# Graph network over 3125 nodes with normalisation, sparsification and neighbour aggregation

A Trainium2 kernel in raw Bass, and a series of changes to it. Each change is traced through the code, then its result is given.

The kernel turns 50000 edges into a count matrix, tile by tile, with 25 tiles of 125 nodes. In the branch `total > E - 1`, DVE writes one-hot sets into `hots` (`quick_hots`), PE multiplies them into PSUM (`fill`), ACT copies the banks into two alternating slabs (`quick_copy`), PE transposes the slabs, and DVE copies the result into `ct`. The branch `total < E` fills the same slabs from windows of 25 nodes instead of 5, with loops whose trips come from `table`. Between the fills, PE also transposes and broadcasts statistics for scaling (`bounds_t`, `bounds_row`, `scales_b`) and one dense product per tile (`own_product`). Semaphores such as `win_hot`, `win_done`, `win_read`, `slab_ready` and `tr_free` order the engines, and the later layers use `ct` for the aggregations.

## The inputs

The reference program's inputs, by name, type and shape:

~~~text
x: float32 [3125, 256]
src: int32 [50000]
dst: int32 [50000]
L0_gnn_W0: float32 [256, 512]
L0_gnn_b0: float32 [256]
L0_gnn_W1: float32 [256, 512]
L0_gnn_b1: float32 [256]
L1_gnn_W_self: float32 [256, 256]
L1_gnn_W_neigh: float32 [256, 256]
~~~

## The kernel

This version passes the check below. Parts that the changes do not touch are left out, as marked.

~~~python
from contextlib import ExitStack
import concourse.bass as bass
from concourse import mybir
N, E, F = 3125, 50000, 256
P = 125
NT = N // P
CH = E // P
PARTS = ((0, 112), (112, P))
BOTH = 16 * len(PARTS)
SLAB = N + 3
G = 4
W = 25
WT = P // W
NW = N // W
QW = 5
QKEY = NT * QW
QN = N // QW
QG = QN // P
QJ = 2
QS = 128
SETS = [(0, 8), (8, 16), (16, 25)]
BW = 4
FILLS = 7
SHIFTS = [64, 32, 16, 8]
XC = [0, 9, 17, 25]
PACK = 128
KEY = NT * W
B0W = 13
EQ, EG = 4, CH // 4
YS = 2.0 ** 10
NSC = 8
NST = 12
PC = P + 1
REG = NT * PC
HELD = 8
CR = 6
ZG = 5
MAXK = 32
EPS = 1e-5
NEG = -3.0e38
ROUND = 12582912.0
TG = [7, 6, 6, 6]
TG0 = [0, 7, 13, 19]
DG = [(0, 9), (9, 17), (17, 25)]
F32, F16, I32 = mybir.dt.float32, mybir.dt.float16, mybir.dt.int32
ALU = mybir.AluOpType
ACT = mybir.ActivationFunctionType
X = mybir.AxisListType.X
ds = bass.ds
def gnn(nc, x, src, dst, w0, b0, w1, b1, wself, wneigh, out):
    ctx = ExitStack()
    with ctx:
        sem_names = set()
        def sem(name):
            assert name not in sem_names
            sem_names.add(name)
            return ctx.enter_context(nc.semaphore(name))
        class Arena:
            def __init__(self, at, end):
                self.at, self.end = (at + 31) // 32 * 32, end
            def __call__(self, name, shape, dt):
# ... lines 62 to 65 left out
                self.at += (size + 31) // 32 * 32
                assert self.at <= self.end, (name, self.at, self.end)
                return t
        keep = Arena((nc.sbuf_base + 31) // 32 * 32, nc.sbuf_usable_end)
        ct_at = keep.at
        ct = keep("ct", [P, NT, NT, PC], F16)
        region = [ct[:, b].rearrange("p t c -> p (t c)") for b in range(NT)]
# ... lines 73 to 77 left out
        rdeg = [keep(f"rdeg{l}", [P, NT], F32) for l in range(2)]
        rdeg_dst = keep("rdeg_dst", [P, NT], F32)
        deg_part = keep("deg_part", [P, NT, len(DG)], F32)
        epsb = keep("epsb", [P, 1], F32)
        epsy = keep("epsy", [P, 1], F32)
        xs32 = xs[:, :, :].bitcast(F32)
        shared_at = keep.at
        bld = Arena(shared_at, nc.sbuf_usable_end)
        slab = [bld(f"slab{i}", [P, SLAB], F16) for i in range(2)]
        slab3 = [t[:, 0:N].rearrange("p (b d) -> p b d", d=P) for t in slab]
        hots_at = bld.at
        hots = [bld(f"hots{i}", [QS, hi - lo, 2, 128], F16) for i, (lo, hi) in enumerate(SETS)]
        jobs = bld("jobs", [QS, QN, 2, 2], F16)
        iota128 = bld("iota128", [QS, 128], F16)
        matched = bld("matched", [1, 1], I32)
        general = Arena(hots_at, hots_at + 2 * NT * 256)
        key_hot = [general(f"key_hot{k}", [P, KEY], F16) for k in range(G)]
        src_hot = [general(f"src_hot{k}", [P, 128], F16) for k in range(G)]
        iota16 = general("iota16", [P, KEY], F16)
        key_t = general("key_t", [P, CH + G], F32)
        srcp_t = general("srcp_t", [P, CH + G], F32)
        woff = general("woff", [P, NW], F32)
        table = general("table", [1, 2, 128], I32)
        w0_parts = bld("w0_parts", [128, 2, 2, 2 * F], F16)
        x_t16 = bld("x_t16", [128, 4, 128], F16)
        xscaled = bld("xscaled", [P, F], F32)
        xparts = [bld(f"xparts{i}", [P, 2 * F], F16) for i in range(2)]
        own = bld("own", [P, 2, 2 * F], F32)
        held = [Arena(ct_at + (b * REG + HELD * PC) * 2, ct_at + (b + 1) * REG * 2) for b in range(19, NT)]
        w_t = [held[l]("w_t%d" % l, [128, 4, F], F32) for l in range(2)]
        ws_nat = held[2]("ws_nat", [128, 2, F], F32)
        wn_nat = held[2]("wn_nat", [128, 2, F], F32)
        w_parts = [held[3 + l]("w_parts%d" % l, [128, 2, 2, 2 * F], F16) for l in range(2)]
        w_scaled = held[5]("w_scaled", [128, 2, 2 * F], F32)
        pre = Arena(ct_at, ct_at + (19 * REG + HELD * PC) * 2)
        edges_i = pre("edges_i", [EG, 2, EQ, P], I32)
        edges_f = pre("edges_f", [EG, 2, EQ, P], F32)
# ... lines 115 to 168 left out
        own_st = lay("own_st", [P, F], F32)
        tree_at = lay.at
        tree = lay("tree", [P, 5 * PC], F32)
        tree2 = lay("tree2", [P, 2 * PC], F32)
# ... lines 173 to 180 left out
        zt = a1[:, :, :].bitcast(F32)
        parts = [xs, a1]
        res = Arena(tree_at, tree_at + 8 * 7 * PC)
        x_in = [res(f"x_in{i}", [P, F], F32) for i in range(2)]
        topk = Arena(ct_at, ct_at + 2 * REG)
        hn = [topk(f"hn{i}", [P, F], F32) for i in range(2)]
        work = [topk(f"work{i}", [P, F], F32) for i in range(2)]
        z_st = [topk(f"z_st{i}", [P, F], F32) for i in range(2)]
        c_dram = nc.dram_tensor("c_dram", (NT, P, N), F16).ap()
        wparts_dram = nc.dram_tensor("wparts_dram", (2, 128, 8 * F), F16).ap()
        own_dram = nc.dram_tensor("own_dram", (NT, P, F), F32).ap()
        own1_dram = nc.dram_tensor("own1_dram", (NT, P, F), F32).ap()
        z_dram = nc.dram_tensor("z_dram", (NT, P, F), F32).ap()
        x_t = x.rearrange("(t p) f -> t p f", p=P)
        out_t = out.rearrange("(t p) f -> t p f", p=P)
        bank = [ctx.enter_context(nc.psum_tensor(f"bank{i}", [128, 512], F32)) for i in range(8)]
        tr16 = [bank[4 + i][:, :].bitcast(F16).rearrange("p (k c) -> p k c", c=128) for i in range(2)]
        tp = [bank[i][:, 0:4 * P].rearrange("p (c n) -> p c n", c=4) for i in (5, 6, 7)]
        agg, dense = bank[0:3], bank[3:5]
        out3 = [bank[i] for i in (7, 2, 0, 1, 5, 6, 3, 4)]
        const_ready = sem("const_ready")
        src_loaded, dst_loaded = sem("src_loaded"), sem("dst_loaded")
        x_loaded, w_loaded, wn_loaded, b_loaded = sem("x_loaded"), sem("w_loaded"), sem("wn_loaded"), sem("b_loaded")
        edge_keys, win_lims, lims_rows = sem("edge_keys"), sem("win_lims"), sem("lims_rows")
        keys_t, lims_b, rows_t = sem("keys_t"), sem("lims_b"), sem("rows_t")
        diag_ready = sem("diag_ready")
        wt_psum, wt_copied = sem("wt_psum"), sem("wt_copied")
        stat_ready, stat_psum, stat_red, stat_row = sem("stat_ready"), sem("stat_psum"), sem("stat_red"), sem("stat_row")
        scale_row, scale_psum, scale_ready = sem("scale_row"), sem("scale_psum"), sem("scale_ready")
        table_ready, act_sums = sem("table_ready"), sem("act_sums")
        before_ready, firsts_b, pick_ready, picked = sem("before_ready"), sem("firsts_b"), sem("pick_ready"), sem("picked")
# ... lines 212 to 215 left out
        unscale_ready = sem("unscale_ready")
        win_hot, win_done, win_read = sem("win_hot"), sem("win_done"), sem("win_read")
        slab_ready, tr_zeroed, eye_added, deg_summed = sem("slab_ready"), sem("tr_zeroed"), sem("eye_added"), sem("deg_summed")
        tr_cleared = sem("tr_cleared")
        hot_ready, jobs_done = sem("hot_ready"), sem("jobs_done")
# ... lines 221 to 244 left out
        def home(T):
            return (T + 1) % NT
        block = ctx.enter_context(nc.Block())
        @block.sync
        def _(sp):
# ... lines 250 to 253 left out
            for lo, hi in PARTS:
                sp.dma_start(xs32[lo:hi, :, :], x.rearrange("(t p) f -> p t f", p=P)[lo:hi]).then_inc(x_loaded, 16)
            sp.dma_start(wn_nat[:, :, :], wneigh.rearrange("(h p) k -> p h k", p=128)).then_inc(wn_loaded, 16)
            sp.dma_start(ws_nat[:, :, :], wself.rearrange("(h p) k -> p h k", p=128)).then_inc(ws_loaded, 16)
            sp.dma_start(bcol[:, :], b0.rearrange("(h p) -> p h", p=128),
                         allow_slow_non_contiguous=True).then_inc(b_loaded, 16)
            def store_slab(t):
                sp.wait_ge(slab_ready, t + 1)
                for lo, hi in PARTS:
                    sp.dma_start(c_dram[t, lo:hi, :], slab[t % 2][lo:hi, 0:N]).then_inc(slab_stored[t % 2], 16)
            def store_own(t):
                sp.wait_ge(own_copied, t + 2)
                sp.dma_start(own_dram[t], own[:, t % 2, 0:F]).then_inc(own_stored[t % 2], 16)
# ... lines 267 to 284 left out
            def load_w(l):
                sp.dma_start(w_lay[:, :, :, :].rearrange("p h q f -> p (h q f)"), wparts_dram[l]).then_inc(w_in[l], 16)
            def load_bias(l, b):
                sp.dma_start(bias_sb[:, :], b.rearrange("(o f) -> o f", o=1).broadcast_to([P, F])
                             ).then_inc(bias_loaded[l], 16)
# ... lines 290 to 296 left out
            def store_own1(T):
                sp.wait_ge(own1_copied, T + 1)
                sp.dma_start(own1_dram[T], own_st[:, :]).then_inc(own1_stored, 16)
# ... lines 300 to 308 left out
            def load_x(T):
                if T > 1:
                    sp.wait_ge(x_read, T - 1)
                sp.dma_start(x_in[T % 2][:, :], x_t[T]).then_inc(x_in_loaded[T % 2], 16)
            def load_c(T):
                if T >= CR:
                    sp.wait_ge(c_loaded[T % CR], BOTH * (T // CR))
                for lo, hi in PARTS:
                    sp.dma_start(region[home(T)][lo:hi, 0:N], c_dram[T, lo:hi, :]).then_inc(c_loaded[T % CR], 16)
            def store_z(T):
                sp.wait_ge(z_copied, T + 1)
                sp.dma_start(z_dram[T], z_st[T % 2][:, :]).then_inc(z_stored[T % 2], 16)
# ... lines 321 to 343 left out
            def load_z(g):
                sp.dma_start(zt[:, g * ZG:(g + 1) * ZG, :], z_dram[g * ZG:(g + 1) * ZG].rearrange("t p f -> p t f")
                             ).then_inc(z_loaded[g], 16)
# ... lines 347 to 356 left out
        def _(pool):
# ... lines 358 to 401 left out
            def step(ins):
                steps[0] += 1
                ins.then_inc(pool_step, 1)
                pool.wait_ge(pool_step, steps[0])
# ... lines 406 to 418 left out
            def split_x(t):
                if t > 1:
                    pool.wait_ge(own_tp, t - 1)
                split(xparts[t % 2][:, 0:F], xparts[t % 2][:, F:2 * F], xscaled[:, :], xs32[:, t, :],
                      scales[0:P, 0:1].broadcast_to([P, F]), x_split, t + 1)
# ... lines 424 to 450 left out
            def add_bias(k):
                pool.wait_ge(own_loaded[k % 2], 16 * (k // 2 + 1))
                nc.gpsimd.tensor_tensor(own_in[k % 2][:, :], own_in[k % 2][:, :], bias_sb[:, :], ALU.add).then_inc(own_biased, 1)
# ... lines 454 to 474 left out
            def y_low(T):
                pool.wait_ge(y_high, T + 1)
                out = part[T % 2]
                nc.gpsimd.tensor_tensor(out[:, F:2 * F], t2[(NT + T) % 2][:, :], out[:, 0:F], ALU.subtract).then_inc(y_ready, 1)
            def sp_low(T):
                pool.wait_ge(sp_high, T + 1)
                nc.gpsimd.tensor_tensor(xs[:, T, F:2 * F], work[T % 2][:, :], xs[:, T, 0:F], ALU.subtract).then_inc(sp_ready, 1)
# ... lines 482 to 491 left out
        NCONST = 23
        @block.vector
        def _(dve):
            done = [0]
            def step(ins):
                done[0] += 1
                ins.then_inc(dve_step, 1)
                dve.wait_ge(dve_step, done[0])
            v = nc.vector
            def whole_part(j, size, step):
                step(v.tensor_scalar(hi_f[:, j], edges_f[:, j], 1.0 / size, 0.5 / size - 0.5, ALU.mult, ALU.add))
                step(v.tensor_scalar(hi_f[:, j], hi_f[:, j], ROUND, -ROUND, ALU.add, ALU.add))
            def floats(j):
                v.tensor_copy(edges_f[:, j], edges_i[:, j]).then_inc(edges_ready, 1)
                dve.wait_ge(edges_ready, 2 - j)
            def coded(w, step):
                step(v.scalar_tensor_tensor(key[:, :, :], hi_f[:, 1], float(NT * w - w), edges_f[:, 1], ALU.mult, ALU.add))
                step(v.scalar_tensor_tensor(srcp[:, :, :], hi_f[:, 0], -float(P), edges_f[:, 0], ALU.mult, ALU.add))
                step(v.scalar_tensor_tensor(key[:, :, :], hi_f[:, 0], float(w), key[:, :, :], ALU.mult, ALU.add))
# ... lines 511 to 535 left out
            def wide(m, n):
                return m.rearrange("p (g o) -> p g o", o=1).broadcast_to([P, QG, n])
# ... lines 538 to 556 left out
            v.tensor_reduce(hits[:, :], row_key[:, :, :].rearrange("p g s -> p (g s)"), X, ALU.add).then_inc(count_ready, 1)
            def job_out(seg, bank_, at, w0_, w1_):
                n = w1_ - w0_
                v.tensor_scalar(jobs[:, w0_:w1_, seg, :],
                                bank_[:, at:at + n].rearrange("p (w o) -> p w o", o=1).broadcast_to([QS, n, 2]),
                                -1.0, float(QKEY), ALU.max, ALU.min).then_inc(cols_copied, 1)
            dve.wait_ge(cols_t, 2)
            job_out(1, bank[4], 0, 0, 4 * P)
# ... lines 565 to 567 left out
            def general_table():
                count = [0]
                def step(ins):
                    count[0] += 1
                    ins.then_inc(slow_step, 1)
                    dve.wait_ge(slow_step, count[0])
# ... lines 574 to 578 left out
                for j in range(2):
                    for g in range(EQ):
                        last = v.tensor_scalar(wdiag[:, j, g, :], identf[0:EG, 0:EG], wlim[:, j, g:g + 1], None, ALU.mult)
                last.then_inc(diag_ready, 1)
                dve.wait_ge(keys_t, 1)
                step(v.memset(key_t[:, CH:CH + G], -1.0))
# ... lines 585 to 606 left out
            def bound_parts():
                dve.wait_ge(stat_ready, 3)
                v.tensor_reduce(stat[0:P, 0:1], xmax[:, 0:3], X, ALU.max).then_inc(stat_ready, 1)
                dve.wait_ge(b_loaded, 16)
                v.tensor_reduce(stat[:, 3:5], bcol[:, :].rearrange("p (h o) -> p h o", o=1), X, ALU.max,
                                apply_absolute_value=True).then_inc(stat_ready, 1)
                dve.wait_ge(wn_loaded, 16)
                v.tensor_reduce(stat[:, 5:7], wn_nat[:, :, :], X, ALU.max, apply_absolute_value=True
                                ).then_inc(stat_ready, 1)
                dve.wait_ge(eye_added, 2)
                v.tensor_reduce(stat[:, 7:9], ws_nat[:, :, :], X, ALU.max, apply_absolute_value=True
                                ).then_inc(stat_ready, 1)
            def bound_rows():
                dve.wait_ge(stat_psum, 1)
                v.tensor_reduce(stat_r[:, 0:1], bank[6][0:NST, 0:128], X, ALU.max).then_inc(stat_red, 1)
                v.tensor_reduce(stat_r[:, 1:2], bank[6][0:NST, 0:128], X, ALU.add).then_inc(stat_red, 1)
            def bounds():
                count = [0]
                def step(ins):
                    count[0] += 1
                    ins.then_inc(bound_step, 1)
                    dve.wait_ge(bound_step, count[0])
                dve.wait_ge(stat_row, 1)
                step(v.tensor_copy(sv[:, :, :], bank[6][0:1, 0:2 * NST].rearrange("p (a b) -> p a b", a=2)))
                for at, a, b in ((0, 0, 0), (3, 1, 2), (4, 10, 11), (5, 7, 8), (6, 5, 6)):
                    v.tensor_tensor(bound[:, at:at + 1], sv[:, 0, a:a + 1], sv[:, 0, b:b + 1], ALU.max).then_inc(bound_step, 1)
                    count[0] += 1
                step(v.tensor_tensor(sw[:, 1:2], sv[:, 0, 3:4], sv[:, 0, 4:5], ALU.max))
                step(v.tensor_tensor(sw[:, 2:3], bound[:, 0:1], bound[:, 3:4], ALU.mult))
                step(v.tensor_tensor(bound[:, 1:2], sw[:, 2:3], sw[:, 1:2], ALU.add))
                step(v.tensor_tensor(bound[:, 7:8], bound[:, 1:2], bound[:, 4:5], ALU.mult))
                step(v.tensor_tensor(sw[:, 3:4], sv[:, 1, 5:6], sv[:, 1, 6:7], ALU.add))
                step(v.tensor_scalar(bound[:, 2:3], sw[:, 3:4], 1.01 * F ** 0.5, None, ALU.mult))
                step(v.tensor_scalar(bound[:, 5:6], bound[:, 5:6], 1.0, None, ALU.add))
                step(v.tensor_scalar(bound2[:, :], bound[:, :], 1e-20, None, ALU.max))
                step(v.tensor_scalar(svi[:, 0:NSC], bound2[:, :].bitcast(I32), 0x7F800000, None, ALU.bitwise_and))
                step(v.tensor_scalar(sbits[:, 0:NSC], svi[:, 0:NSC], -1.0, float(268 << 23), ALU.mult, ALU.add))
                step(v.tensor_copy(srow[:, 0:NSC], sbits[:, 0:NSC].bitcast(F32)))
                v.tensor_scalar(srow[:, NSC:2 * NSC], svi[:, 0:NSC].bitcast(F32), 2.0 ** -14, None, ALU.mult).then_inc(scale_row, 1)
            def scales_out():
                for b in (bank[4], bank[5]):
                    v.memset(b[:, :], 0.0).then_inc(tr_cleared, 1)
                dve.wait_ge(scale_psum, 1)
                v.tensor_copy(scales[:, :], bank[6][:, 32:32 + 2 * NSC]).then_inc(scale_ready, 1)
                dve.wait_ge(scale_ready, 1)
                v.tensor_tensor(unscale[:, 0:2], scales[:, NSC:NSC + 2], scales[:, NSC + 3:NSC + 5], ALU.mult
                                ).then_inc(unscale_ready, 1)
                v.tensor_scalar(unscale[:, 2:4], scales[:, NSC + 5:NSC + 7], 1.0 / YS, None, ALU.mult
                                ).then_inc(unscale_ready, 1)
                dve.wait_ge(unscale_ready, 2)
                for at, a, b in ((4, 0, 1), (5, 1, 7), (6, 3, 2)):
                    v.tensor_tensor(unscale[:, at:at + 1], unscale[:, a:a + 1], scales[:, b:b + 1], ALU.mult
                                    ).then_inc(unscale_ready, 1)
            def quick_hots(t, k):
                lo, hi = SETS[k]
                n = 2 * (hi - lo)
                if t:
                    dve.wait_ge(win_done, FILLS * (t - 1) + (2, 4, FILLS)[k])
                iota = iota128[:, :].rearrange("p (o a d) -> p o a d", o=1, d=2).broadcast_to([QS, n, 64, 2])
                job = jobs[:, NT * t + lo:NT * t + hi].rearrange("p w g (o d) -> p (w g) o d", o=1).broadcast_to([QS, n, 64, 2])
                v.tensor_tensor(hots[k][:, :, :, :].rearrange("p w g (a d) -> p (w g) a d", d=2), iota, job, ALU.is_equal
                                ).then_inc(win_hot, 1)
            def tr_copy(t, g):
                dve.wait_ge(tr_done, 4 * t + g + 1)
                v.tensor_copy(ct[:, TG0[g]:TG0[g] + TG[g], t, :], tr16[g % 2][0:P, 0:TG[g], 0:PC]).then_inc(tr_free, 1)
            def general_hots(w):
                first = dve.value_load(table[0:1, 0, ds(w, 1)], min_val=0, max_val=CH)
                g0 = dve.value_load(table[0:1, 1, ds(w, 1)], min_val=0, max_val=NW * CH)
                g1 = dve.value_load(table[0:1, 1, ds(w + 1, 1)], min_val=0, max_val=NW * CH)
                off = woff[:, ds(w, 1)]
                with dve.Fori(g0, g1) as j:
                    chunk = nc.s_assert_within((j - g0) * G + first, 0, CH,
                                               skip_runtime_bounds_check_because="groups cover whole chunks up to the padding")
                    for k in range(G):
                        dve.wait_ge(jobs_done, j * G + k + 1)
                        v.tensor_scalar(src_hot[k][:, 0:P], iota16[0:P, 0:P], srcp_t[:, ds(chunk + k, 1)], None,
                                        ALU.is_equal)
                        v.tensor_scalar(key_hot[k][:, :], iota16[0:P, :], off, key_t[:, ds(chunk + k, 1)], ALU.add,
                                        ALU.is_equal).then_inc(hot_ready, 1)
            dve.wait_ge(matched_ready, 1)
            dve.wait_ge(cols_copied, 4)
            total = dve.value_load(matched[0:1, 0:1], min_val=0, max_val=E)
            with dve.If(total > E - 1):
                for k in range(3):
                    quick_hots(0, k)
                bound_parts()
                quick_hots(1, 0)
                bound_rows()
                quick_hots(1, 1)
                bounds()
                scales_out()
                quick_hots(1, 2)
                for t in range(1, NT):
                    tr_copy(t - 1, 0)
                    if t + 1 < NT:
                        quick_hots(t + 1, 0)
                    tr_copy(t - 1, 1)
                    if t + 1 < NT:
                        quick_hots(t + 1, 1)
                    tr_copy(t - 1, 2)
                    tr_copy(t - 1, 3)
                    if t + 1 < NT:
                        quick_hots(t + 1, 2)
                for g in range(4):
                    tr_copy(NT - 1, g)
            with dve.If(total < E):
                general_table()
                bound_parts()
                bound_rows()
                bounds()
                scales_out()
                with dve.Fori(0, NW) as w:
                    general_hots(w)
            dve.wait_ge(tr_free, 4 * NT + 2)
            dve.wait_ge(slab_stored[0], BOTH * 13)
            dve.wait_ge(slab_stored[1], BOTH * 12)
            dve.wait_ge(own_stored[0], 16 * 14)
            dve.wait_ge(own_stored[1], 16 * 13)
            dve.wait_ge(own_done, NT)
            dve.wait_ge(a0_split, NT + 2)
            def noted(ins):
                done[0] += 1
                ins.then_inc(dve_step, 1)
                return done[0]
# ... lines 731 to 753 left out
            def second_half(l, T):
                k = l * NT + T
                v.scalar_tensor_tensor(t2[k % 2][:, :], agg[k % 3][0:P, F:2 * F], rdeg[l][:, T:T + 1], t2[k % 2][:, :],
                                       ALU.mult, ALU.add).then_inc(t2_ready, 1)
            def a1_low(T):
                dve.wait_ge(a1_hi, T + 1)
                v.scalar_tensor_tensor(a1[:, T, F:2 * F], dense[T % 2][0:P, F:2 * F], unscale[0:P, 5:6], a1[:, T, 0:F],
                                       ALU.mult, ALU.subtract).then_inc(a1_lo, 1)
# ... lines 762 to 776 left out
            a1_low(NT - 1)
            dve.wait_ge(deg_summed, NT * len(DG))
            step(v.tensor_reduce(rdeg_dst[:, :], deg_part[:, :, :], X, ALU.add))
            step(v.tensor_scalar(rdeg_dst[:, :], rdeg_dst[:, :], 1.0, None, ALU.max))
# ... lines 781 to 791 left out
            def replace(T, r):
                b = T % 2
                dve.wait_ge(dve_step, found[T])
                replaced[T] = noted(v.match_replace(work[b][:, :], m8[b][:, :], (work if r else hn)[b][:, :], NEG))
            def keep_largest(T):
                b = T % 2
                dve.wait_ge(dve_step, replaced[T])
                v.scalar_tensor_tensor(work[b][:, :], work[b][:, :], NEG, hn[b][:, :], ALU.is_equal, ALU.mult
                                       ).then_inc(sparse_ready, 1)
# ... lines 801 to 852 left out
        def _(act):
# ... lines 854 to 873 left out
            for l in range(2):
                for h in range(2):
                    act.wait_ge(wt_psum, 2 * l + h + 1)
                    b = bank[6 + h]
                    a.activation(w_t[l][:, :, h * 128:(h + 1) * 128],
                                 b[:, :].rearrange("p (c o) -> p c o", c=4), ACT.Copy).then_inc(wt_copied, 1)
            def job_out(seg, bank_, at, w0_, w1_):
                n = w1_ - w0_
                a.activation(jobs[:, w0_:w1_, seg, :],
                             bank_[:, at:at + n].rearrange("p (w o) -> p w o", o=1).broadcast_to([QS, n, 2]), ACT.Copy
                             ).then_inc(cols_copied, 1)
# ... lines 885 to 888 left out
            job_out(0, bank[5], 0, 4 * P, QN)
            def win_copy(t, par, u):
                w = t * WT + u
                g1 = act.value_load(table[0:1, 1, ds(w + 1, 1)], min_val=0, max_val=NW * CH)
                act.wait_ge(jobs_done, g1 * G + G)
                if u == 0:
                    act.wait_ge(slab_stored[par], (t if par == 0 else t - 1) * (BOTH // 2))
                q = (par + u) % 2
                out0 = slab3[par][:, 0:B0W, u * W:(u + 1) * W]
                out1 = slab3[par][:, B0W:NT, u * W:(u + 1) * W]
                a.activation(out0, bank[2 * q][0:P, 0:B0W * W].rearrange("p (b d) -> p b d", d=W), ACT.Copy)
                a.activation(out1, bank[2 * q + 1][0:P, 0:(NT - B0W) * W].rearrange("p (b d) -> p b d", d=W),
                             ACT.Copy).then_inc(win_free, 1)
                if u == WT - 1:
                    act.wait_ge(win_free, w + 3)
                    act.sem_inc(slab_ready, 1)
            def quick_copy(t, f):
                act.wait_ge(win_done, FILLS * t + f + 1)
                if f == 0 and t > 1:
                    act.wait_ge(slab_stored[t % 2], BOTH * (t // 2))
                n = min(BW, NT - BW * f)
                a.activation(slab3[t % 2][:, :, f * BW * QW:(f * BW + n) * QW].rearrange("p b (w d) -> p b w d", d=QW),
                             bank[(FILLS * t + f) % 4][0:P, 0:n * QKEY].rearrange("p (w b d) -> p b w d", b=NT, d=QW),
                             ACT.Copy).then_inc(slab_ready if f == FILLS - 1 else win_read, 1)
            def tr_copy(t, g):
                act.wait_ge(tr_done, 4 * t + g + 1)
                a.activation(ct[:, TG0[g]:TG0[g] + TG[g], ds(t, 1), :].rearrange("p b o s -> p (b o) s"),
                             tr16[g % 2][0:P, 0:TG[g], 0:PC], ACT.Copy).then_inc(tr_free, 1)
            def own_t(t):
                act.wait_ge(own_tp, t + 1)
                a.activation(x_t16[:, :, 0:P], tp[2], ACT.Copy).then_inc(own_tcopied, 1)
            def own_copy(t, par, m):
                act.wait_ge(own_done, t + 1)
                act.wait_ge(own_stored[par], 16 * m + 16)
                act.wait_ge(a0_split, t + 1)
                a.activation(own[:, par, :], bank[6][0:P, :], ACT.Copy, scale=unscale[0:P, 4:5]).then_inc(own_copied, 1)
            def ready_for_own():
                act.wait_ge(unscale_ready, 5)
                act.sem_inc(own_copied, 1)
                for i in range(2):
                    act.sem_inc(own_stored[i], 16)
            def quick_copies():
                for f in range(FILLS):
                    quick_copy(0, f)
                ready_for_own()
# ... lines 934 to 970 left out
            def tr_out(i):
                act.wait_ge(tp_done, i + 1)
                if i > 1:
                    act.wait_ge(mm_done, i - 1)
                a.activation(tr_sb[i % 2][:, :, 0:P], tp[i % 2], ACT.Copy).then_inc(tp_copied, 1)
            def part_free(i):
                if i > 1:
                    act.wait_ge(tp_done, i - 1)
            def h_high(T):
                act.wait_ge(t2_ready, T + 1)
                part_free(T)
                a.activation(part[T % 2][:, 0:F], t2[T % 2][:, :], ACT.Relu).then_inc(hi_ready, 1)
            def own1_out(T):
                act.wait_ge(mm_done, T + 1)
# ... lines 985 to 989 left out
            def degree(T, k):
                lo, hi = DG[k]
                if T or k:
                    act.wait_ge(deg_summed, len(DG) * T + k)
                a.activation(unread[:, 0:(hi - lo) * P].rearrange("p (b s) -> p b s", s=P), ct[:, lo:hi, T, 0:P], ACT.Copy, accum_out=deg_part[:, T, k:k + 1]).then_inc(deg_summed, 1)
            act.wait_ge(tr_zeroed, 2)
            act.wait_ge(tr_free, 4 * NT + 2)
            for k in range(len(DG)):
                degree(0, k)
            for T in range(NT):
# ... lines 1000 to 1007 left out
                if T == NT - 2:
                    act.wait_ge(deg_summed, NT * len(DG))
                if T:
                    own1_out(T - 1)
# ... lines 1012 to 1022 left out
            def root(T):
                act.wait_ge(var_ready, T + 1)
                a.activation(sd[T % 2][:, 0:1], mv[T % 2][:, 1:2], ACT.Sqrt, bias=epsy[:, :], scale=1.0 / YS ** 2
                             ).then_inc(sd_ready, 1)
            def y_high_part(T):
                act.wait_ge(normed, T + 1)
                part_free(NT + T)
                a.activation(part[T % 2][:, 0:F], t2[(NT + T) % 2][:, :], ACT.Copy).then_inc(y_high, 1)
            def sp_high_part(T):
                act.wait_ge(sparse_ready, T + 1)
                a.activation(xs[:, T, 0:F], work[T % 2][:, :], ACT.Copy).then_inc(sp_high, 1)
# ... lines 1034 to 1050 left out
        def _(pe):
            mm = nc.tensor.matmul
            for g in range(EQ):
                pe.wait_ge(before_ready, g + 1)
                for out, lo, hi in ((bank[0], 0, 4 * P), (bank[1], 4 * P, QN)):
                    last = mm(out[0:EG, 0:hi - lo], ones_h[:, :], before[:, g, lo:hi], start=g == 0, stop=g == EQ - 1,
                              skip_group_check=True)
                    if g == EQ - 1:
                        last.then_inc(firsts_b, 1)
            def weights_t(l, h):
                for c in range(4):
                    last = nc.tensor.transpose(bank[6 + h][:, c * 128:(c + 1) * 128],
                                               w_nat[:, l, h, c * 128:(c + 1) * 128], identf[:, :])
                last.then_inc(wt_psum, 1)
            pe.wait_ge(w_loaded, 32)
            pe.wait_ge(const_ready, 3)
# ... lines 1067 to 1070 left out
            for k in range(3):
                for i in range(2 * k, min(2 * k + 2, QG)):
                    for j in range(QJ):
                        at = (i % 2 * QJ + j) * P
                        for g in range(EQ):
                            last = mm(bank[1 + k][0:P, at:at + P], pick[:, g, j, i * P:(i + 1) * P], packed[:, g, :],
                                      start=g == 0, stop=g == EQ - 1, skip_group_check=True)
                last.then_inc(picked, 1)
            for h in range(2):
                pe.wait_ge(wt_copied, h + 1)
                weights_t(1, h)
            def slots_t(m, i, out, at):
                return nc.tensor.transpose(out[:, at:at + P], m[:, i, :], identf[0:P, 0:P])
            pe.wait_ge(row_copied, 3)
            pe.wait_ge(cols_ready, 1)
            for i in range(QG - 1):
                last = slots_t(row_src, i, bank[3], i * P)
            last.then_inc(cols_t, 1)
            slots_t(row_src, QG - 1, bank[5], 0)
            pe.wait_ge(cols_ready, 2)
            slots_t(row_col, QG - 1, bank[5], P)
            for i in range(QG - 1):
                last = slots_t(row_col, i, bank[4], i * P)
            last.then_inc(cols_t, 1)
            pe.wait_ge(count_ready, 1)
            mm(bank[2][0:1, 256:257], hits[:, :], onesq[:, 0:1], start=True, stop=True).then_inc(counted, 1)
            def general_table():
                pe.wait_ge(edge_keys, 2)
                for j, (m, b) in enumerate(((srcp, bank[0]), (key, bank[1]))):
                    for g in range(EQ):
                        last = nc.tensor.transpose(b[0:P, g * EG:(g + 1) * EG], m[:, g, :], identf[0:EG, 0:EG])
                last.then_inc(keys_t, 1)
                pe.wait_ge(diag_ready, 1)
                for j in range(2):
                    for g in range(EQ):
                        last = mm(bank[2 + j][0:P, g * EG:(g + 1) * EG], onesq[0:EG, :], wdiag[:, j, g, :],
                                  start=True, stop=True)
                last.then_inc(lims_b, 1)
                pe.wait_ge(win_lims, 1)
                mm(bank[4][0:1, 0:P], lim[:, 2:3], identf[0:P, 0:P], start=True, stop=True)
                mm(bank[4][0:1, 128:128 + P], lim[:, 6:7], identf[0:P, 0:P], start=True, stop=True).then_inc(rows_t, 1)
                pe.wait_ge(table_ready, 1)
            def bounds_t():
                pe.wait_ge(stat_ready, 7)
                pe.wait_ge(act_sums, 1)
                pe.wait_ge(wt_copied, 4)
                nc.tensor.transpose(bank[6][0:NST, 0:128], stat[:, :], identf[:, :]).then_inc(stat_psum, 1)
            def bounds_row():
                pe.wait_ge(stat_red, 2)
                mm(bank[6][0:1, 0:NST], stat_r[:, 0:1], identf[0:NST, 0:NST], start=True, stop=True)
                mm(bank[6][0:1, NST:2 * NST], stat_r[:, 1:2], identf[0:NST, 0:NST], start=True, stop=True).then_inc(stat_row, 1)
            def scales_b():
                pe.wait_ge(scale_row, 1)
                mm(bank[6][:, 32:32 + 2 * NSC], onesf[:, :], srow[:, :], start=True, stop=True).then_inc(scale_psum, 1)
            pe.wait_ge(matched_ready, 1)
            pe.wait_ge(cols_copied, 4)
            pe.sem_inc(jobs_done, G)
            def job(q, k, start, stop):
                pe_kw = dict(start=start, stop=stop, skip_group_check=True)
                mm(bank[2 * q][0:P, 0:B0W * W], src_hot[k][:, 0:P], key_hot[k][:, 0:B0W * W], **pe_kw)
                mm(bank[2 * q + 1][0:P, 0:(NT - B0W) * W], src_hot[k][:, 0:P], key_hot[k][:, B0W * W:KEY], **pe_kw
                   ).then_inc(jobs_done, 1)
            def fill(t, f):
                n = FILLS * t + f
                k = 0 if f < 2 else 1 if f < 4 else 2
                pe.wait_ge(win_hot, 3 * t + k + 1)
                if n >= 4:
                    t4, f4 = divmod(n - 4, FILLS)
                    if f4 == FILLS - 1:
                        pe.wait_ge(slab_ready, t4 + 1)
                    else:
                        pe.wait_ge(win_read, (FILLS - 1) * t4 + f4 + 1)
                for u in range(BW * f, min(BW * f + BW, NT)):
                    hot, at = hots[k][:, u - SETS[k][0]], u % BW * QKEY
                    last = mm(bank[n % 4][:, at:at + QKEY], hot[:, 0, :], hot[:, 1, 0:QKEY], start=True, stop=True,
                              skip_group_check=True)
                last.then_inc(win_done, 1)
            def window(t, par, u):
                w = t * WT + u
                q = (par + u) % 2
                g0 = pe.value_load(table[0:1, 1, ds(w, 1)], min_val=0, max_val=NW * CH)
                g1 = pe.value_load(table[0:1, 1, ds(w + 1, 1)], min_val=0, max_val=NW * CH)
                pe.wait_ge(win_free, w + 1)
                for k in range(G):
                    pe.wait_ge(hot_ready, g0 * G + k + 1)
                    job(q, k, k == 0, False)
                with pe.If(g0 + 1 < g1):
                    with pe.Fori(g0 + 1, g1) as j:
                        for k in range(G):
                            pe.wait_ge(hot_ready, j * G + k + 1)
                            job(q, k, False, False)
            def transposes(t, par, g):
                pe.wait_ge(slab_ready, t + 1)
                pe.wait_ge(tr_free, 4 * t + g + 1)
                for i in range(TG[g]):
                    last = nc.tensor.transpose(tr16[g % 2][:, i, 0:P],
                                               slab[par][:, (TG0[g] + i) * P:(TG0[g] + i) * P + 128], ident16[:, 0:P])
                last.then_inc(tr_done, 1)
            def in_parts(out, lhs, w, halves=(0, 1)):
                for h in halves:
# ... lines 1171 to 1174 left out
            def turn(out, parts, done):
                for c in range(4):
                    last = mm(out[:, c, :], parts[:, c * 128:(c + 1) * 128], ident16[:, 0:P], start=True, stop=True)
                last.then_inc(done, 1)
            def own_transposes(t, par):
                pe.wait_ge(x_split, t + 1)
                turn(tp[2], xparts[par], own_tp)
            def own_product(t, h):
                if h == 0:
                    pe.wait_ge(own_tcopied, t + 1)
                    pe.wait_ge(own_copied, t + 1)
                    pe.wait_ge(w0_split, 2)
                last = in_parts(bank[6][0:P, :], lambda k: x_t16[:, k, 0:P], w0_parts, (h,))
                if h == 1:
                    last.then_inc(own_done, 1)
            def windows():
                for u in range(WT):
                    window(0, 0, u)
                pe.wait_ge(tr_cleared, 2)
                with pe.Fori(0, NT // 2) as m:
                    t = m * 2 + 1
                    for par, tt in ((1, t), (0, t + 1)):
                        for u in range(WT):
                            window(tt, par, u)
                            if u < 4:
                                transposes(tt - 1, 1 - par, u)
                            if u == 1:
                                own_transposes(tt - 1, 1 - par)
                            if u >= 3:
                                own_product(tt - 1, u - 3)
            def fills():
                for f in range(4):
                    fill(0, f)
                bounds_t()
                for f in range(4, FILLS):
                    fill(0, f)
                bounds_row()
                scales_b()
                pe.wait_ge(tr_cleared, 2)
                for t in range(1, NT):
                    par = (t - 1) % 2
                    fill(t, 0)
                    transposes(t - 1, par, 0)
                    fill(t, 1)
                    own_transposes(t - 1, par)
                    transposes(t - 1, par, 1)
                    fill(t, 2)
                    fill(t, 3)
                    transposes(t - 1, par, 2)
                    own_product(t - 1, 0)
                    fill(t, 4)
                    fill(t, 5)
                    transposes(t - 1, par, 3)
                    own_product(t - 1, 1)
                    fill(t, 6)
            total = pe.value_load(matched[0:1, 0:1], min_val=0, max_val=E)
            with pe.If(total > E - 1):
                fills()
            with pe.If(total < E):
                general_table()
                bounds_t()
                bounds_row()
                scales_b()
                windows()
            transposes(NT - 1, 0, 0)
            own_transposes(NT - 1, 0)
            transposes(NT - 1, 0, 1)
            transposes(NT - 1, 0, 2)
            transposes(NT - 1, 0, 3)
            own_product(NT - 1, 0)
            own_product(NT - 1, 1)
            def block_of(T, t):
                return region[T][:, t * PC:t * PC + (128 if t < NT - 1 else P)]
            def aggregate(l, T, t0, t1):
                k = l * NT + T
                if t0 == 0 and k > 2:
                    pe.wait_ge(t2_ready, k - 2)
                for t in range(t0, t1):
                    lhs = block_of(T, t)
                    ins = mm(agg[k % 3][0:lhs.shape[1], :], lhs, parts[l][:, t, :], start=t == 0, stop=t == NT - 1,
                             skip_group_check=True)
                if t1 == NT:
                    ins.then_inc(agg_done, 1)
            def turn_h(T):
                pe.wait_ge(lo_ready, T + 1)
                if T > 1:
                    pe.wait_ge(tp_copied, T - 1)
                turn(tp[T % 2], part[T % 2], tp_done)
            def turn_y(T):
                pe.wait_ge(y_ready, T + 1)
                pe.wait_ge(tp_copied, NT + T - 1)
                turn(tp[(NT + T) % 2], part[T % 2], tp_done)
# ... lines 1267 to 1361 left out
_INS = ["x", "src", "dst", "L0_gnn_W0", "L0_gnn_b0", "L0_gnn_W1", "L0_gnn_b1", "L1_gnn_W_self", "L1_gnn_W_neigh"]
def kernel(**inputs):
# ... lines 1364 to 1369 left out
    for name in _INS:
        a = _np.ascontiguousarray(inputs[name])
        arrays[f"in_{name}_dram"] = a
        args.append(nc.dram_tensor(f"in_{name}_dram", a.shape, _mybir.dt.from_np(a.dtype), kind="ExternalInput").ap())
    out = nc.dram_tensor("out_dram", (N, F), _mybir.dt.float32, kind="ExternalOutput").ap()
# ... lines 1375 to 1378 left out
~~~

## The check

Each version is built for the chip and then run in the instruction-level simulator with its race detector on. The run must end, and the outputs must be finite and agree with the reference within bounds. A version can fail by a data race (a PSUM bank conflict among them), a semaphore race, a deadlock, NaN or inf, wrong values, a read of memory that it has not written, or a refusal by the build. The simulator fills memory that was never written with NaN and refuses most reads of bytes that still belong to an earlier tile.

## Change 1, to the kernel above

This one passes the check and is taken as given; a later change starts from it.

~~~diff
--- before.py
+++ after.py
@@ -18,9 +18,8 @@
 QG = QN // P
 QJ = 2
 QS = 128
-SETS = [(0, 8), (8, 16), (16, 25)]
-BW = 4
-FILLS = 7
+SETS = [(0, 7), (7, 13), (13, 19), (19, 25)]
+FILLS = len(SETS)
 SHIFTS = [64, 32, 16, 8]
 XC = [0, 9, 17, 25]
 PACK = 128
@@ -193,7 +192,9 @@
         z_dram = nc.dram_tensor("z_dram", (NT, P, F), F32).ap()
         x_t = x.rearrange("(t p) f -> t p f", p=P)
         out_t = out.rearrange("(t p) f -> t p f", p=P)
-        bank = [ctx.enter_context(nc.psum_tensor(f"bank{i}", [128, 512], F32)) for i in range(8)]
+        pair = [ctx.enter_context(nc.psum_tensor(f"pair{i}", [128, 8, 128], F32)) for i in range(2)]
+        bank = [pair[i // 2][:, 4 * (i % 2):4 * (i % 2) + 4, :].rearrange("p w c -> p (w c)") for i in range(4)]
+        bank += [ctx.enter_context(nc.psum_tensor(f"bank{i}", [128, 512], F32)) for i in range(4, 8)]
         tr16 = [bank[4 + i][:, :].bitcast(F16).rearrange("p (k c) -> p k c", c=128) for i in range(2)]
         tp = [bank[i][:, 0:4 * P].rearrange("p (c n) -> p c n", c=4) for i in (5, 6, 7)]
         agg, dense = bank[0:3], bank[3:5]
@@ -661,7 +662,7 @@
                 lo, hi = SETS[k]
                 n = 2 * (hi - lo)
                 if t:
-                    dve.wait_ge(win_done, FILLS * (t - 1) + (2, 4, FILLS)[k])
+                    dve.wait_ge(win_done, FILLS * (t - 1) + k + 1)
                 iota = iota128[:, :].rearrange("p (o a d) -> p o a d", o=1, d=2).broadcast_to([QS, n, 64, 2])
                 job = jobs[:, NT * t + lo:NT * t + hi].rearrange("p w g (o d) -> p (w g) o d", o=1).broadcast_to([QS, n, 64, 2])
                 v.tensor_tensor(hots[k][:, :, :, :].rearrange("p w g (a d) -> p (w g) a d", d=2), iota, job, ALU.is_equal
@@ -687,7 +688,7 @@
             dve.wait_ge(cols_copied, 4)
             total = dve.value_load(matched[0:1, 0:1], min_val=0, max_val=E)
             with dve.If(total > E - 1):
-                for k in range(3):
+                for k in range(FILLS):
                     quick_hots(0, k)
                 bound_parts()
                 quick_hots(1, 0)
@@ -696,17 +697,12 @@
                 bounds()
                 scales_out()
                 quick_hots(1, 2)
+                quick_hots(1, 3)
                 for t in range(1, NT):
-                    tr_copy(t - 1, 0)
-                    if t + 1 < NT:
-                        quick_hots(t + 1, 0)
-                    tr_copy(t - 1, 1)
-                    if t + 1 < NT:
-                        quick_hots(t + 1, 1)
-                    tr_copy(t - 1, 2)
-                    tr_copy(t - 1, 3)
-                    if t + 1 < NT:
-                        quick_hots(t + 1, 2)
+                    for g in range(4):
+                        tr_copy(t - 1, g)
+                        if t + 1 < NT:
+                            quick_hots(t + 1, g)
                 for g in range(4):
                     tr_copy(NT - 1, g)
             with dve.If(total < E):
@@ -906,9 +902,10 @@
                 act.wait_ge(win_done, FILLS * t + f + 1)
                 if f == 0 and t > 1:
                     act.wait_ge(slab_stored[t % 2], BOTH * (t // 2))
-                n = min(BW, NT - BW * f)
-                a.activation(slab3[t % 2][:, :, f * BW * QW:(f * BW + n) * QW].rearrange("p b (w d) -> p b w d", d=QW),
-                             bank[(FILLS * t + f) % 4][0:P, 0:n * QKEY].rearrange("p (w b d) -> p b w d", b=NT, d=QW),
+                lo, hi = SETS[f]
+                n = hi - lo
+                a.activation(slab3[t % 2][:, :, lo * QW:hi * QW].rearrange("p b (w d) -> p w b d", d=QW),
+                             pair[f % 2][0:P, 0:n, 0:QKEY].rearrange("p w (b d) -> p w b d", d=QW),
                              ACT.Copy).then_inc(slab_ready if f == FILLS - 1 else win_read, 1)
             def tr_copy(t, g):
                 act.wait_ge(tr_done, 4 * t + g + 1)
@@ -1132,17 +1129,15 @@
                    ).then_inc(jobs_done, 1)
             def fill(t, f):
                 n = FILLS * t + f
-                k = 0 if f < 2 else 1 if f < 4 else 2
-                pe.wait_ge(win_hot, 3 * t + k + 1)
-                if n >= 4:
-                    t4, f4 = divmod(n - 4, FILLS)
-                    if f4 == FILLS - 1:
-                        pe.wait_ge(slab_ready, t4 + 1)
+                pe.wait_ge(win_hot, n + 1)
+                if n >= 2:
+                    t2, f2 = divmod(n - 2, FILLS)
+                    if f2 == FILLS - 1:
+                        pe.wait_ge(slab_ready, t2 + 1)
                     else:
-                        pe.wait_ge(win_read, (FILLS - 1) * t4 + f4 + 1)
-                for u in range(BW * f, min(BW * f + BW, NT)):
-                    hot, at = hots[k][:, u - SETS[k][0]], u % BW * QKEY
-                    last = mm(bank[n % 4][:, at:at + QKEY], hot[:, 0, :], hot[:, 1, 0:QKEY], start=True, stop=True,
+                        pe.wait_ge(win_read, (FILLS - 1) * t2 + f2 + 1)
+                for u in range(SETS[f][1] - SETS[f][0]):
+                    last = mm(pair[f % 2][:, u, 0:QKEY], hots[f][:, u, 0, :], hots[f][:, u, 1, 0:QKEY], start=True, stop=True,
                               skip_group_check=True)
                 last.then_inc(win_done, 1)
             def window(t, par, u):
@@ -1215,18 +1210,15 @@
                     par = (t - 1) % 2
                     fill(t, 0)
                     transposes(t - 1, par, 0)
+                    own_transposes(t - 1, par)
                     fill(t, 1)
-                    own_transposes(t - 1, par)
                     transposes(t - 1, par, 1)
                     fill(t, 2)
-                    fill(t, 3)
                     transposes(t - 1, par, 2)
                     own_product(t - 1, 0)
-                    fill(t, 4)
-                    fill(t, 5)
+                    fill(t, 3)
                     transposes(t - 1, par, 3)
                     own_product(t - 1, 1)
-                    fill(t, 6)
             total = pe.value_load(matched[0:1, 0:1], min_val=0, max_val=E)
             with pe.If(total > E - 1):
                 fills()
~~~

## Change 2, on top of change 1

~~~diff
--- before.py
+++ after.py
@@ -1198,10 +1198,10 @@
                             if u >= 3:
                                 own_product(tt - 1, u - 3)
             def fills():
-                for f in range(4):
+                for f in range(2):
                     fill(0, f)
                 bounds_t()
-                for f in range(4, FILLS):
+                for f in range(2, FILLS):
                     fill(0, f)
                 bounds_row()
                 scales_b()
~~~

The change issues `bounds_t` after the second of the four fills of tile 0 instead of after the fourth. Two things are to be checked: whether `stat_ready`, `act_sums` and `wt_copied` can reach the counts awaited in `bounds_t` while `fill(0, 2)` and `fill(0, 3)` are still to come, and whether `quick_hots(1, 0)`, which precedes `bound_rows`, can pass its `win_done` wait by then.

`bounds_t` waits for `stat_ready` 7, `act_sums` 1 and `wt_copied` 4. ACT's loop of four copies into `w_t` gives `wt_copied` 4 ahead of `quick_copies`. On DVE, `bound_parts` adds the last four to `stat_ready`, behind `quick_hots(0, k)`, which skips its `win_done` wait at `t = 0`. `pe.If(total < E)` calls the same `bounds_t()` with no `fill` before it, so the other counts are not owed to a `fill`. On ACT the four `quick_copy(0, f)` run straight into `ready_for_own`, whose `unscale_ready` wait already needs `bounds_t`; `act_sums` cannot stand behind them.

`quick_hots(1, 0)` waits for `win_done` 4·0 + 0 + 1 = 1, which `fill(0, 0)` gives before `bounds_t`. `bound_rows` then takes `stat_psum` 1. `fill(0, 2)` and `fill(0, 3)` need `win_read` 1 and 2, from `quick_copy(0, 0)` and `quick_copy(0, 1)`, and `win_hot` 3 and 4, from tile 0's own loop. They write `pair[0]` and `pair[1]`, so `bank[6]` keeps the transposed statistics until `bounds_row`, and every wait is met.

Verdict: it passes the check.

Result: the version passed the check.

## Change 3, to the kernel above

~~~diff
--- before.py
+++ after.py
@@ -193,7 +193,9 @@
         z_dram = nc.dram_tensor("z_dram", (NT, P, F), F32).ap()
         x_t = x.rearrange("(t p) f -> t p f", p=P)
         out_t = out.rearrange("(t p) f -> t p f", p=P)
-        bank = [ctx.enter_context(nc.psum_tensor(f"bank{i}", [128, 512], F32)) for i in range(8)]
+        pair = [ctx.enter_context(nc.psum_tensor(f"pair{i}", [128, 8, 128], F32)) for i in range(2)]
+        bank = [pair[i // 2][:, 4 * (i % 2):4 * (i % 2) + 4, :].rearrange("p w c -> p (w c)") for i in range(4)]
+        bank += [ctx.enter_context(nc.psum_tensor(f"bank{i}", [128, 512], F32)) for i in range(4, 8)]
         tr16 = [bank[4 + i][:, :].bitcast(F16).rearrange("p (k c) -> p k c", c=128) for i in range(2)]
         tp = [bank[i][:, 0:4 * P].rearrange("p (c n) -> p c n", c=4) for i in (5, 6, 7)]
         agg, dense = bank[0:3], bank[3:5]
~~~

The change allocates the first four PSUM banks as two tensors named `pair` and makes `bank[0]` to `bank[3]` flattened views of their halves. Two things are to be checked: whether each view covers exactly one 2 KiB bank, as the separate tensors did, and whether every use of `bank`, `agg` and `out3` addresses the same elements when handed a view in place of a tensor.

Each `pair` is `[128, 8, 128]` in F32, 4096 bytes per partition. Two of them and the four remaining banks of 2048 bytes make 16384 bytes, which is all of PSUM by the Trainium skill's page "PSUM — Partial Sum Buffer". Multiples of 2 KiB that fill 16 KiB leave no gap, so every tensor starts on a bank boundary. The slice `4 * (i % 2):4 * (i % 2) + 4` takes four rows of 128, 512 floats, starting at byte 0 or 2048. Each view is exactly one bank.

`rearrange("p w c -> p (w c)")` joins a step of 128 with a step of 1, so element `[p, j]` is float j of that bank on partition p. The kernel already handles such a view: `region` is `ct[:, b].rearrange("p t c -> p (t c)")`, sliced again in `block_of` and `load_c`. Uses such as `bank[1 + k][0:P, at:at + P]`, `agg[k % 3][0:P, F:2 * F]` and `quick_copy`'s `[0:P, 0:n * QKEY]` index inside `[128, 512]`. The `bitcast` and `tp` uses take banks 4 to 7, still plain tensors. Every access reaches the same bank and column, under unchanged semaphores.

Verdict: it passes the check.

Result: the version passed the check.

## Change 4, on top of change 2

~~~diff
--- before.py
+++ after.py
@@ -688,7 +688,7 @@
             dve.wait_ge(cols_copied, 4)
             total = dve.value_load(matched[0:1, 0:1], min_val=0, max_val=E)
             with dve.If(total > E - 1):
-                for k in range(FILLS):
+                for k in range(3):
                     quick_hots(0, k)
                 bound_parts()
                 quick_hots(1, 0)
~~~

The change makes the loop that builds the one-hot sets of tile 0 run `quick_hots(0, k)` for three values of `k` instead of `FILLS`. Two things are to be checked: whether `win_hot` reaches the count `n + 1` for every `fill` up to the last tile, and whether `hots[3]` holds tile 0's values when `fill(0, 3)` reads it.

`quick_hots` adds one to `win_hot` per call. DVE now makes three calls for tile 0, four for tile 1 and four for each of tiles 2 to 24: 3 + 4 + 92 = 99. `fill(24, 3)` has n = 4·24 + 3 = 99 and waits for 100, a count that these calls never reach. PE would stop there, but an earlier place fails first.

`fill(0, 3)` waits for `win_hot` 4 and reads `hots[3]`. The three calls for tile 0 give 3. The fourth count comes from `quick_hots(1, 0)`, which needs only `win_done` 1 from `fill(0, 0)` and writes `hots[0]`. The `win_read` wait of 2 is met by `quick_copy(0, 0)` and `quick_copy(0, 1)`, so `fill(0, 3)` goes ahead.

The first call that writes `hots[3]` is `quick_hots(1, 3)`. It waits for `win_done` 4, which `fill(0, 3)` itself gives, and it stands behind `scales_out` on DVE. The matmuls of `fill(0, 3)` therefore take both operands from a set that has not been written. This is tile 0, so it comes long before the missing count of tile 24.

Verdict: it reads memory that it has not written, or goes out of bounds.

Result: the version read memory that it had not written, or went out of bounds.

~~~text
RuntimeError: Attempt to read data for sbuf tensor hots3_66 (id: 23) accessed memory that's uninitialized
~~~
